# A change to a kernel

A Trainium2 kernel in raw Bass for eight cores. Each change is traced through the code before it is run; then its result is given, and at the end why.

## The inputs

From the reference program:

~~~python
kernel_name = 'mk_hybrid_d1_jaxref_r8_df8f11'
~~~

The reference program's inputs, by name, type and shape, before any split over the cores:

~~~text
L0_attn_a_x: float32 [4, 1024, 128]
L0_attn_a_w_qkv: float32 [128, 384]
L0_attn_a_w_out: float32 [128, 128]
L0_attn_a_b_out: float32 [128]
L0_attn_a_gamma: float32 [128]
L0_attn_a_beta: float32 [128]
L0_attn_b_norm_w: float32 [128]
L0_attn_b_skip_w: float32 [256, 128]
L0_attn_b_in_w: float32 [256, 128]
L0_attn_b_conv_w: float32 [256, 1, 4]
L0_attn_b_conv_b: float32 [256]
L0_attn_b_wd1: float32 [64, 256]
L0_attn_b_wd2: float32 [256, 64]
L0_attn_b_wd2_b: float32 [256]
L0_attn_b_wb: float32 [16, 256]
L0_attn_b_wc: float32 [16, 256]
L0_attn_b_A_log: float32 [256, 16]
L0_attn_b_W_D: float32 [256]
L0_attn_b_out_w: float32 [128, 256]
L0_ffn_w_router: float32 [128, 8]
L0_ffn_fc1_w: float32 [8, 128, 256]
L0_ffn_fc2_w: float32 [8, 128, 128]
L0_ffn_gate_w: float32 [128, 256]
L0_ffn_up_w: float32 [128, 256]
L0_ffn_down_w: float32 [256, 128]
~~~

## The kernel

This version passes the check below. Parts that the changes do not touch are left out, as marked.

~~~python
from contextlib import ExitStack
import concourse.bass as bass
from concourse import mybir
F32 = mybir.dt.float32
F32R = mybir.dt.float32r
BF16 = mybir.dt.bfloat16
ALU = mybir.AluOpType
ACT = mybir.ActivationFunctionType
AX_X = mybir.AxisListType.X
CORES = 8
BATCHES, S, D = 4, 1024, 128
P = 128
TB = S // P
HALF = S // 2
HALVES = S // HALF
CT = HALF // P
H, HD = 16, 8
HG = 4
GROUPS = H // HG
STRIP = P // HG
TERMS = STRIP // HD
E, TOPK, I = 8, 2, 128
# ... lines 23 to 25 left out
MT = ME // P
# ... lines 27 to 29 left out
KERN_EPS = 1e-6
# ... lines 31 to 34 left out
class Chain:
    def __init__(self, sem):
        self.sem, self.n = sem, 0
    def did(self, ins):
        ins.then_inc(self.sem, 1)
        self.n += 1
    def wait(self, eng):
        eng.wait_ge(self.sem, self.n)
class Tokens:
    def __init__(self, nc, ctx, name):
        sb = lambda n, s: ctx.enter_context(nc.sbuf_tensor(f"{name}_{n}", s, F32))
        sem = lambda n: ctx.enter_context(nc.semaphore(f"{name}_{n}"))
# ... lines 47 to 49 left out
        self.step = Chain(sem("steps"))
    def take(self, dve, tiles, src):
        for t in tiles:
            self.step.did(dve.bn_stats(self.stats[:, t], src(t)))
        self.step.wait(dve)
        for t in tiles:
            self.step.did(dve.bn_aggr(self.moments[:, t], self.stats[:, t]))
        self.step.wait(dve)
        r = slice(tiles[0], tiles[-1] + 1)
        dve.tensor_scalar(self.var_eps[:, r], self.moments[:, r, 1], LN_EPS, None, ALU.add).then_inc(self.var_ready, 1)
# ... lines 60 to 67 left out
BLOCKS = HALVES * GROUPS
# ... lines 69 to 81 left out
FIRST = ("k", 0, 0), ("q", 0, 0)
COMPACT = ("k", 1), ("k", 0), ("q", 0), ("q", 1)
# ... lines 84 to 86 left out
def misc_tasks():
    tasks = {m: ("compact", which, half) for (which, half), m in zip(COMPACT, COMPACT_AT) if m is not None}
    for b in range(BLOCKS - 1):
        tasks[(b + 1) * TB + (1 if b + 1 == GROUPS else 6)] = ("turn", b)
# ... lines 91 to 95 left out
def attention(nc, k, a, ff):
    with ExitStack() as ctx:
        sb = lambda n, s, d=F32: ctx.enter_context(nc.sbuf_tensor("att_" + n, s, d))
        pb = lambda n, w: ctx.enter_context(nc.psum_tensor("att_" + n, [P, w], F32))
        sem = lambda n: ctx.enter_context(nc.semaphore("att_" + n))
        tokens = Tokens(nc, ctx, "att_in")
        w_qk = {"q": sb("w_q", [P, GROUPS, P]), "k": sb("w_k", [P, GROUPS, P])}
# ... lines 103 to 106 left out
        two_terms = sb("two_terms", [P, len(COMPACT), 2, HALF], F32R)
        w_heads, w_first = ({which: sb(f"w_{part}_{which}", [P, P]) for which in "qk"} for part in ("heads", "first"))
# ... lines 109 to 116 stand in the diff
        weights_loaded, rows_loaded = sem("weights_loaded"), sem("rows_loaded")
        xn_ready, xn_turned, xnT_ready = sem("xn_ready"), sem("xn_turned"), sem("xnT_ready")
        projected, high_ready, first_split = sem("projected"), sem("high_ready"), sem("first_split")
        strips_loaded = [sem(f"strips_loaded{n}") for n in range(len(SPREAD_SETS))]
# ... lines 121 to 127 stand in the diff
        tasks = misc_tasks()
        weights_total, rows_total = 3 * 16, HG * TERMS * 16
# ... lines 130 to 134 left out
        def wait_split(eng, which, g, half):
            if (which, g, half) in FIRST:
                eng.wait_ge(first_split, FIRST.index((which, g, half)) + 1)
# ... lines 138 to 143 stand in the diff
                src = a["x"][halves[h]].rearrange("(t p) d -> p t d", p=P)
                sp.dma_start(k.x[:, tiles[h][0]:tiles[h][-1] + 1], src).then_inc(k.x_loaded[h], 16)
            for j in range(HG):
                for term in range(TERMS):
                    rows = a["low_rows"][j * STRIP + term * HD:j * STRIP + (term + 1) * HD]
                    sp.dma_start(low_rows[j * STRIP + term:(j + 1) * STRIP:TERMS], rows).then_inc(rows_loaded, 16)
            sp.wait_ge(weights_loaded, weights_total)
            def spread_strips(n, g, spread):
                which, half = COMPACT[n]
                heads = slice(g * STRIP, (g + 1) * STRIP)
                for part, ready in enumerate((high_ready, first_split)):
                    sp.wait_ge(ready, len(FIRST) + n + 1)
                    for term in STRIP_TERMS[which][part]:
                        sp.dma_start(qk[which][term::TERMS, g, halves[half]].bitcast(F32),
                                     two_terms[heads, n, part].bitcast(F32)).then_inc(strips_loaded[spread], 16)
            for spread, spreads in enumerate(SPREAD_SETS):
                if spread == len(SPREAD_SETS) - 1:
                    for dst, name in ((k.b_out, "b_out"), (k.gamma, "gamma"), (k.beta, "beta"), (k.before, "before")):
                        sp.dma_start(dst[:, :], a[name].broadcast_to([P, a[name].shape[1]])).then_inc(k.consts_loaded, 16)
# ... lines 163 to 166 left out
        @block.gpsimd
        def _(pool):
# ... lines 169 to 178 left out
            def spread_parts():
                pool.wait_ge(k.ident_loaded, 16)
                pool.tensor_copy(k.ident_b[:, :], k.ident[:, :]).then_inc(k.spread_ready, 1)
                pool.wait_ge(k.consts_loaded, k.consts_total)
                pool.tensor_copy(k.spread[:, :, :], k.part_rows[:, :].unsqueeze(2).broadcast_to([P, E, P])).then_inc(k.spread_ready, 1)
            pool.wait_ge(weights_loaded, weights_total)
            for which in "kq":
                once = w_qk[which][:, :, :].rearrange("p g (j r) -> p g j r", j=HG)[:, :, :, 0:HD]
                pool.tensor_copy(w_heads[which][:, :].rearrange("p (g j r) -> p g j r", g=GROUPS, j=HG), once).then_inc(ones_set, 1)
# ... lines 188 to 190 left out
            pool.tensor_tensor(k.xn[:, :, :], xn[:, :, :], over(k.b_out), ALU.add).then_inc(k.xn_kept, 1)
            pool.tensor_tensor(k.x[:, :, :], k.x[:, :, :], over(k.beta), ALU.add).then_inc(k.beta_added, 1)
# ... lines 193 to 197 left out
            for t in range(MC):
                pool.tensor_tensor(k.conv_w[:, t], k.in_w[:, :], k.conv_w[:, t], ALU.mult).then_inc(k.made_ready, 1)
            pool.tensor_tensor(k.w_d_diag[:, :, :], k.ident[:, :].unsqueeze(1).broadcast_to([P, MT, P]),
                               k.w_d[:, :].unsqueeze(2).broadcast_to([P, MT, P]), ALU.mult).then_inc(k.w_d_ready, 1)
            pool.wait_ge(k.exp_a, 1)
            pool.tensor_scalar(k.neg_a[:, :, :], k.neg_a[:, :, :], -1.0, 1.0, ALU.mult, ALU.mult).then_inc(k.neg_a_ready, 1)
# ... lines 204 to 207 left out
        def _(act):
            act.dma_start(k.ident[:, :], a["ident"]).then_inc(k.ident_loaded, 16)
# ... lines 210 to 212 left out
            def v_out(h):
# ... lines 214 to 216 left out
                act.copy(out, v_place[h].rearrange("p (t h d) -> p t h d", t=CT, d=HD)).then_inc(v_ready, 1)
# ... lines 218 to 223 left out
            def o_out(b):
                act.wait_ge(valued, (b + 1) * TB)
                if b >= 2:
                    act.wait_ge(o_turned, b - 1)
                act.copy(oT[:, b % 2], psO[:, :]).then_inc(o_copied, 1)
# ... lines 229 to 231 left out
            def compact_high(n):
                act.wait_ge(projected, len(FIRST) + n + 1)
                act.copy(two_terms[:, n, 0], psM[:, :]).then_inc(high_ready, 1)
# ... lines 235 to 258 left out
        def _(dve):
# ... lines 260 to 271 left out
            for which, g, _ in FIRST:
                terms = w_qk[which][:, g].rearrange("p (j t c) -> p j c t", j=HG, t=TERMS)
                dve.tensor_copy(w_first[which][:, :].rearrange("p (j c t) -> p j c t", j=HG, t=TERMS), terms).then_inc(xn_ready, 1)
            dve.wait_ge(rows_loaded, rows_total)
            def split(n):
                which, g, half = FIRST[n]
                low = 2 + low_of[which]
                dve.wait_ge(high_ready, n + 1)
                dve.scalar_tensor_tensor(out=qk[which][:, g, halves[half]], in0=high[:, n].bitcast(F32),
                                         scalar=low_rows[:, low:low + 1], in1=first_place[n],
                                         op0=ALU.mult, op1=ALU.add).then_inc(first_split, 1)
            def compact_low(n):
                dve.wait_ge(high_ready, len(FIRST) + n + 1)
                dve.tensor_tensor(two_terms[:, n, 1], psM[:, :], two_terms[:, n, 0].bitcast(F32), ALU.subtract).then_inc(first_split, 1)
# ... lines 286 to 288 left out
            def relu(q):
                u, j = divmod(q, 2)
                dve.wait_ge(scored, q + 1)
                if u >= W_RING:
# ... lines 293 to 323 stand in the diff
                pe.wait_ge(xn_ready, TB + 1 + [at[0] for at in FIRST].index(which))
                return pe.matmul(out, w_first[which][:, :], xnT[:, halves[half]], start=True, stop=True)
            def project_heads(which, half):
                pe.wait_ge(ones_set, 3)
                return pe.matmul(psM[:, :], w_heads[which][:, :], xnT[:, halves[half]], start=True, stop=True)
# ... lines 329 to 337 left out
            for h in range(HALVES):
                pe.wait_ge(xn_ready, (h + 1) * CT)
                for t in tiles[h]:
                    mm = pe.transpose(scores[0][:, t * P:(t + 1) * P], xn[:, t], k.ident[:, :])
                mm.then_inc(xn_turned, 1)
            pe.wait_ge(weights_loaded, weights_total)
            for n, (which, g, half) in enumerate(FIRST):
                pe.wait_ge(xnT_ready, half + 1)
                project(which, g, half, first_place[n]).then_inc(projected, 1)
# ... lines 347 to 350 left out
            def score(m):
                half, g, kt = m // (GROUPS * TB), m // TB % GROUPS, m % TB
                wait_split(pe, "q", g, half)
                wait_split(pe, "k", g, kt // CT)
                for pair in range(2):
# ... lines 356 to 362 left out
                    for j in range(2):
# ... lines 364 to 366 left out
                        pe.matmul(scores[u % RING][:, halves[j]], qk["k"][r, g, kt * P:(kt + 1) * P],
                                  qk["q"][r, g, halves[half]], start=True, stop=True).then_inc(scored, 1)
            def values(m):
                g, kt, b = m // TB % GROUPS, m % TB, m // TB
                if kt == 0:
                    pe.wait_ge(v_ready, HALVES)
                    if b:
                        pe.wait_ge(o_copied, b)
                for j in range(HG):
                    wait_relu(pe, 4 * m + j)
# ... lines 377 to 387 stand in the diff
            free, turned = (first_split, len(FIRST) + 1), 0
            for m in range(STEPS):
                if m + 1 < STEPS:
                    score(m + 1)
                if m in tasks:
                    pe.wait_ge(*free)
                    kind, *which = tasks[m]
                    if kind == "compact":
# ... lines 396 to 402 stand in the diff
                        if which[0] == "turn_heads":
                            pe.wait_ge(o_done, GROUPS)
                        ff.pe_stages[which[0]](pe, 0)
# ... lines 406 to 412 stand in the diff
RING_H = 3
NEXT = dict(turn_heads=-1, heads_out=-1, project_heads=-1, out_sum=0, out_stats=0, out_scale=0, out_root=0, add_normed=1,
            in_stats=2, in_root=2, in_norm=3, turn_xn=3, xn_out=4, xn_low=4, route=4, compare=5, rank=6, take=7,
            tanh=8, shares=8, turn_parts=8, parts_out=9)
class Experts:
    def __init__(self, nc, k, ctx, name, first_tile, chunks, after_attention):
        sb = lambda n, s, d=F32: ctx.enter_context(nc.sbuf_tensor(name + "_" + n, s, d))
        sem = lambda n: ctx.enter_context(nc.semaphore(name + "_" + n))
        self.nc, self.k, self.name, self.first_tile, self.chunks, self.after_attention = nc, k, name, first_tile, chunks, after_attention
        self.in_tokens = Tokens(nc, ctx, name + "_in")
        self.xn = sb("xn", [P, CT, D])
        self.xnT = [sb("xnT_" + n, [P, chunks, HALF], F32R) for n in ("high", "low")]
# ... lines 425 to 428 left out
        self.parts, self.partsT = sb("parts", [P, CT, P], BF16), sb("partsT", [P, chunks, HALF], BF16)
        self.parts_zeroed, self.step = sem("parts_zeroed"), Chain(sem("steps"))
# ... lines 431 to 451 left out
    def zero_parts(self, pool):
        pool.memset(self.parts[:, :, :], 0.0).then_inc(self.parts_zeroed, 1)
# ... lines 454 to 457 left out
    def add_normed(self, pool, c):
# ... lines 459 to 461 left out
        for j, t in enumerate(self.tiles(c)):
            pool.tensor_scalar(yn[:, j], yn[:, j], self.out_tokens.rstd[:, t:t + 1], 1.0, ALU.mult, ALU.mult).then_inc(self.yn_ready, 1)
        pool.wait_ge(self.yn_ready, (c + 1) * CT)
        pool.wait_ge(self.k.beta_added, 1)
        pool.tensor_tensor(x, x, yn[:, :, :], ALU.add).then_inc(self.x_added, 1)
    def heads_out(self, act, c):
        act.wait_ge(self.heads_turned, c + 1)
        act.copy(self.headsT[:, :], self.psX[:, :]).then_inc(self.headsT_ready, 1)
    def xn_out(self, act, c):
        act.wait_ge(self.xn_turned, c + 1)
        act.copy(self.xnT[0][:, c], self.psX[:, :]).then_inc(self.xnT_ready, 1)
# ... lines 473 to 475 left out
    def parts_out(self, act, c):
        act.wait_ge(self.parts_turned, c + 1)
        act.copy(self.partsT[:, c], self.psX[:, 0:HALF // 2].bitcast(BF16)).then_inc(self.partsT_ready, 1)
    def out_sum(self, dve, c):
        dve.wait_ge(self.k.xn_kept, 1)
        dve.wait_ge(self.heads_projected, c + 1)
        dve.tensor_tensor(self.y[:, :, :], self.psY[:, :].rearrange("p (t d) -> p t d", d=D), self.chunk(self.k.xn, c), ALU.add).then_inc(self.y_taken, 1)
# ... lines 483 to 485 left out
    def out_scale(self, dve, c):
# ... lines 487 to 489 left out
        for j, t in enumerate(self.tiles(c)):
            dve.scalar_tensor_tensor(out=self.yn[:, j], in0=self.y[:, j], scalar=self.out_tokens.moments[:, t, 0:1], in1=self.k.gamma[:, :],
                                     op0=ALU.subtract, op1=ALU.mult).then_inc(self.scaled_ready, 1)
# ... lines 493 to 502 left out
    def xn_low(self, dve, c):
        dve.wait_ge(self.xnT_ready, c + 1)
        dve.tensor_tensor(self.xnT[1][:, c], self.psX[:, :], self.xnT[0][:, c].bitcast(F32), ALU.subtract).then_inc(self.xn_low_ready, 1)
# ... lines 506 to 513 left out
    def rank_experts(self, dve, c):
        above, equal, step = self.above[:, :, :, :], self.equal[:, :, :, :], self.step
        before = self.k.before[:, :].rearrange("p (a b) -> p a b", a=E).unsqueeze(1).broadcast_to([P, CT, E, E])
        dve.wait_ge(self.k.consts_loaded, self.k.consts_total)
        step.wait(dve)
        step.did(dve.tensor_tensor(equal, equal, before, ALU.mult))
        step.wait(dve)
        step.did(dve.tensor_tensor(above, above, equal, ALU.add))
        step.wait(dve)
        step.did(dve.tensor_reduce(self.rank[:, :, :], above, AX_X, ALU.add))
    def take_experts(self, dve, c):
        step = self.step
        step.wait(dve)
        step.did(dve.tensor_scalar(self.taken[:, :, :], self.rank[:, :, :], TOPK - 0.5, None, ALU.is_lt))
        step.wait(dve)
        step.did(dve.tensor_tensor(self.taken_logit[:, :, :], self.logit[:, :, :], self.taken[:, :, :], ALU.mult))
        step.wait(dve)
        step.did(dve.tensor_reduce(self.logit_sum[:, :], self.taken_logit[:, :, :], AX_X, ALU.add))
        step.wait(dve)
        dve.scalar_tensor_tensor(out=self.margin[:, :, :], in0=self.logit_sum[:, :].unsqueeze(2).broadcast_to([P, CT, E]),
                                 scalar=-0.5, in1=self.logit[:, :, :], op0=ALU.mult, op1=ALU.add).then_inc(self.margin_ready, 1)
    def split_shares(self, dve, c):
        step, share, rest, parts = self.step, self.share[:, :, :], self.rest[:, :, :], self.parts
# ... lines 537 to 539 left out
        step.wait(dve)
        step.did(dve.tensor_tensor(share, share, self.taken[:, :, :], ALU.mult))
        step.wait(dve)
# ... lines 543 to 545 left out
        step.wait(dve)
        step.did(dve.tensor_tensor(rest, share, parts[:, :, 0:E], ALU.subtract))
        step.wait(dve)
        step.did(dve.tensor_copy(parts[:, :, E:2 * E], rest))
        step.wait(dve)
# ... lines 551 to 570 left out
    def turn_xn(self, pe, c):
# ... lines 572 to 576 left out
        for j in range(CT):
            mm = pe.transpose(self.psX[:, j * P:(j + 1) * P], self.xn[:, j], self.k.ident[:, :])
# ... lines 579 to 588 left out
    def turn_parts(self, pe, c):
        pe.wait_ge(self.k.spread_ready, 2)
        pe.wait_ge(self.parts_ready, c + 1)
        pe.wait_ge(self.xn_low_ready, c + 1)
# ... lines 593 to 599 stand in the diff
            pb = lambda n: ctx.enter_context(nc.psum_tensor(self.name + "_" + n, [P, HALF], F32))
            sem = lambda n: ctx.enter_context(nc.semaphore(self.name + "_" + n))
            silu, hidden = sb("silu", [P, 2, HALF]), sb("hidden", [P, RING_H, HALF])
            hidden_high, hidden_low = sb("hidden_high", [P, RING_H, HALF], F32R), sb("hidden_low", [P, RING_H, HALF], F32R)
            oT = sb("oT", [P, HALF])
            psP, psG = [pb("psP0"), pb("psP1")], [pb("psG0"), pb("psG1")]
            psC, psO = pb("psC"), pb("psO")
            self.psX, self.psY = pb("psX"), pb("psY")
            p_ready, g_ready, c_ready = sem("p_ready"), sem("g_ready"), sem("c_ready")
# ... lines 609 to 616 stand in the diff
                    for s in range(NE):
                        if not stages_first:
                            body(c, s)
                        if c + 1 < chunks:
# ... lines 621 to 627 left out
            def out_place(c, more):
                return ((psG[0], psP[0]) if beside and c == chunks - 1 else (self.psY, self.psX))[more]
            def down_total(c):
                return (c + 1) * NE + len(parts_of(c, NE - 1)) - 1
            def parts_of(c, s):
                if (c, s) == (chunks - 1, NE - 1):
                    return [(slice(part * HALF // 2, (part + 1) * HALF // 2), part) for part in range(2)]
                return [(slice(0, HALF), 0)]
            def ahead(c, s, by):
                n = c * NE + s + by
                return divmod(n, NE) if n < chunks * NE else None
            if out is not None:
                @block.sync
                def _(sp):
                    stores = [(c, cols, more) for c in range(chunks) for cols, more in parts_of(c, NE - 1)]
                    for c, cols, more in stores:
                        sp.wait_ge(o_added, c + 1 + more)
# ... lines 645 to 647 left out
            if beside is not None:
                @block.sync
                def _(sp):
                    beside.at(sp, "sp", 0)
            LAST_LOW_ON_DVE = out is not None
            def low_signal(c, s, more):
                if LAST_LOW_ON_DVE and (c, s) == (chunks - 1, NE - 1):
                    return hidden_ready, chunks * NE + len(parts_of(c, s)) + more
# ... lines 656 to 660 left out
                    eng.tensor_tensor(hidden_low[:, n % RING_H, cols], hidden[:, n % RING_H, cols], hidden_high[:, n % RING_H, cols].bitcast(F32),
                                      ALU.subtract).then_inc(low_signal(c, s, more)[0], 1)
# ... lines 663 to 671 stand in the diff
                    if beside and c == chunks - 1:
                        beside.at(pool, "pool", s)
                each_expert(pool, self.pool_stages, body)
            @block.scalar
            def _(act):
# ... lines 677 to 690 left out
                def body(c, s):
# ... lines 692 to 694 left out
                    if beside and c == chunks - 1:
                        beside.at(act, "act", s)
                    if s == NE - 1:
                        if c:
                            act.wait_ge(o_turned, c)
                        act.wait_ge(down_done, down_total(c))
                        for cols, _ in parts_of(c, s):
                            act.copy(oT[:, cols], psO[:, cols]).then_inc(o_copied, 1)
# ... lines 703 to 714 left out
            def _(dve):
                def hide(c, s):
                    n = c * NE + s
                    for cols, more in parts_of(c, s):
                        dve.wait_ge(silu_ready, n + 1 + more)
                        if s >= SHARED:
                            m = c * E + s - SHARED
                            dve.wait_ge(c_ready, m + 1)
                            dve.tensor_tensor(silu[:, s % 2, cols], silu[:, s % 2, cols], psC[:, cols], ALU.mult).then_inc(shared_out, 1)
# ... lines 724 to 727 left out
                        dve.tensor_tensor(hidden[:, n % RING_H, cols], silu[:, s % 2, cols], psG[s % 2][:, cols], ALU.mult).then_inc(hidden_ready, 1)
                def body(c, s):
                    if ahead(c, s, 2):
                        hide(*ahead(c, s, 2))
                    if beside and c == chunks - 1:
                        beside.at(dve, "dve", s)
                    if s == NE - 1:
                        if LAST_LOW_ON_DVE and c == chunks - 1:
                            low_out(dve, c, s)
                        for cols, more in parts_of(c, s):
                            x = self.chunk(k.x, c)[:, cols.start // P:cols.stop // P]
                            dve.wait_ge(o_turned, c + 1 + more)
                            dve.tensor_tensor(x, x, out_place(c, more)[:, cols].rearrange("p (t d) -> p t d", d=D), ALU.add).then_inc(o_added, 1)
# ... lines 741 to 746 stand in the diff
                    self.xn_low(dve, 0)
                    self.compare(dve, 0)
                    self.rank_experts(dve, 0)
# ... lines 750 to 754 left out
            @block.tensor
            def _(pe):
                pe.wait_ge(k.w_low_ready, len(k.ffn_split))
                pe.wait_ge(k.spread_ready, 2)
                def up(c, s):
                    n, e = c * NE + s, ORDER[s]
                    pe.wait_ge(self.xn_low_ready, c + 1)
                    if n >= 2:
                        pe.wait_ge(hidden_ready, n - 1)
                    x = [half[:, c] for half in self.xnT]
                    self.product(pe, psP[s % 2][:, :], [w[:, e, 0:I] for w in w1], x).then_inc(p_ready, 1)
                    self.product(pe, psG[s % 2][:, :], [w[:, e, I:2 * I] for w in w1], x).then_inc(g_ready, 1)
# ... lines 767 to 773 left out
                def down(c, s):
                    n, e = c * NE + s, ORDER[s]
                    if s == 0 and c:
                        pe.wait_ge(o_copied, c)
# ... lines 778 to 783 left out
                def turn_out(c):
                    pe.wait_ge(self.logit_taken, min(c + 2, chunks))
                    if c:
                        pe.wait_ge(o_added, c)
                    for cols, more in parts_of(c, NE - 1):
                        pe.wait_ge(o_copied, c + 1 + more)
                        for j in range(cols.start // P, cols.stop // P):
                            mm = pe.transpose(out_place(c, more)[:, j * P:(j + 1) * P], oT[:, j * P:(j + 1) * P], k.ident[:, :])
                        mm.then_inc(o_turned, 1)
# ... lines 793 to 795 left out
                def body(c, s):
                    if ahead(c, s, 2):
                        share_out(*ahead(c, s, 2))
                    if ahead(c, s, 3):
                        up(*ahead(c, s, 3))
                    down(c, s)
                    if beside and c == chunks - 1:
                        beside.at(pe, "pe", s)
                    if s == NE - 1:
# ... lines 805 to 812 stand in the diff
                    self.turn_xn(pe, 0)
                    warm(WARM_LOW)
                    self.route(pe, 0)
                    up(0, 0)
                    up(0, 1)
                up(0, 2)
                if not first_done:
# ... lines 820 to 823 left out
BANKS = 3
# ... lines 825 to 852 left out
class StateSpace:
    BESIDE = dict(take=0, root=1, normalise=1, turn=2, xT_out=3, convolve0=3, convolve1=4,
                  channels0=5, channels1=5, lower=5, low_out=6, raise_z=6, magnitude=7, soften=8, make_delta=8, suffix=9)
    def __init__(self, nc, k, ctx, experts):
        sb = lambda n, s, d=F32: ctx.enter_context(nc.sbuf_tensor("ssm_" + n, s, d))
        sem = lambda n: ctx.enter_context(nc.semaphore("ssm_" + n))
        self.nc, self.k, self.experts = nc, k, experts
# ... lines 860 to 866 left out
        self.step = Chain(sem("steps"))
# ... lines 868 to 879 left out
    def take(self, dve, h):
        step, r, var = self.step, self.rows[h], self.moments[:, self.rows[h], 1]
        for t in self.tiles[h]:
            step.did(dve.bn_stats(self.stats[:, t], self.k.x[:, t]))
        step.wait(dve)
        for t in self.tiles[h]:
            step.did(dve.bn_aggr(self.moments[:, t], self.stats[:, t]))
        step.wait(dve)
        dve.tensor_scalar(self.squares[:, 0, r], var, LN_EPS, None, ALU.add).then_inc(self.squares_ready, 1)
        dve.tensor_scalar(self.squares[:, 1, r], var, 1.0 + LN_EPS, LN_EPS * LN_EPS, ALU.mult, ALU.add).then_inc(self.squares_ready, 1)
        dve.tensor_scalar(self.neg_mean[:, r], self.moments[:, r, 0], -1.0, None, ALU.mult).then_inc(self.squares_ready, 1)
    def root(self, pool, h):
        r = self.rows[h]
        pool.wait_ge(self.squares_ready, 3 * (h + 1))
        half = self.k.minus_half[:, :].rearrange("p (a t) -> p a t", a=2)
        pool.tensor_tensor(self.roots[:, :, r], self.squares[:, :, r], half, ALU.pow).then_inc(self.roots_ready, 1)
# ... lines 896 to 903 left out
    def normalise(self, pool, h):
        pool.wait_ge(self.roots_ready, h + 1)
        if h:
            pool.wait_ge(self.turned, h)
        for j, t in enumerate(self.tiles[h]):
            self.scaled(pool, self.xr[:, j], t, 1).then_inc(self.xr_ready, 1)
    def turn(self, pe, h, psT):
        pe.wait_ge(self.xr_ready, (h + 1) * CT)
        for j in range(CT):
            mm = pe.transpose(psT[:, j * P:(j + 1) * P], self.xr[:, j], self.k.ident[:, :])
        mm.then_inc(self.turned, 1)
# ... lines 915 to 949 left out
    def load_b(self, sp, i):
        h, n = UNITS[i]
        row = FEED_PLACE[i] % ROWS
        sp.dma_start(self.b_all[:, row], self.k.bc_rows[n:n + 1, self.halves[h]].broadcast_to([P, HALF])).then_inc(self.b_loaded[row], 16)
# ... lines 954 to 969 left out
    def make_delta(self, dve, h, psZ):
        dve.wait_ge(self.soft_ready, (h + 1) * SOFT_STEPS)
        for e in range(MT):
            dve.scalar_tensor_tensor(out=self.delta[:, e, self.halves[h]], in0=psZ[e][:, :], scalar=0.0, in1=self.soft[:, e],
                                     op0=ALU.max, op1=ALU.add).then_inc(self.delta_ready, 1)
    def add_up(self, dve):
        first = self.halves[0]
        dve.wait_ge(self.suffix_set, 1 + MT)
        for e in range(MT):
            dve.wait_ge(self.delta_ready, e + 1)
            later = self.delta[:, e, first]
            dve.tensor_tensor_scan(self.suffix[:, e, HALF - 2::-1], self.one[:, 0:1].broadcast_to([P, HALF - 1]), later[:, HALF - 1:0:-1],
                                   0.0, ALU.mult, ALU.add).then_inc(self.suffix_ready, 1)
            dve.scalar_tensor_tensor(out=self.dx[:, e, first], in0=self.delta[:, e, first], scalar=self.k.keep[:, 0:1],
                                     in1=self.xs[:, e, first], op0=ALU.mult, op1=ALU.mult).then_inc(self.dx_ready, 1)
    def feed_on_pool(self, pool, i):
# ... lines 986 to 989 left out
        pool.tensor_tensor(self.feed[:, i % SSM_RING], self.dx[:, :, cols], b, ALU.mult).then_inc(self.pool_feed, 1)
    def feed_own(self, dve):
        cols = self.halves[HALVES - 1]
        for e in range(MT):
            dve.wait_ge(self.delta_ready, (HALVES - 1) * MT + e + 1)
            dve.tensor_tensor(self.dx[:, e, cols], self.delta[:, e, cols], self.xs[:, e, cols], ALU.mult).then_inc(self.dx_ready, 1)
    def at(self, eng, name, s):
        ff = self.experts
        psX, psY = ff.psX, ff.psY
        here = [stage for stage in self.BESIDE if self.BESIDE[stage] == s]
        if name == "dve":
            if "take" in here:
# ... lines 1002 to 1005 left out
                eng.wait_ge(ff.o_added, 1)
# ... lines 1007 to 1016 left out
        if name == "pe":
            if "turn" in here:
                eng.wait_ge(ff.partsT_ready, ff.chunks)
                self.turn(eng, 0, psX)
            if "convolve0" in here:
                eng.wait_ge(ff.o_added, 1)
                eng.wait_ge(ff.logit_taken, ff.chunks)
# ... lines 1024 to 1030 left out
        if name == "act":
            if "xT_out" in here:
                self.xT_out(eng, 0, psX)
            if "channels0" in here:
                self.channels_out(eng, 0, 0, psY)
            if "channels1" in here:
                self.channels_out(eng, 0, 1, psX)
            if "low_out" in here:
                self.low_out(eng, 0, psY)
            if "magnitude" in here:
                eng.preload_act_table_set("natural_log_exp_and_others")
                self.magnitude(eng, 0, (psX, psY))
# ... lines 1043 to 1048 left out
    def run(self):
        nc, k, xs, xT, halves = self.nc, self.k, self.xs, self.xT, self.halves
        delta, dx, feed, suffix = self.delta, self.dx, self.feed, self.suffix
        with ExitStack() as ctx:
            sb = lambda n, s, d=F32: ctx.enter_context(nc.sbuf_tensor("ssm_" + n, s, d))
            pb = lambda n: ctx.enter_context(nc.psum_tensor("ssm_" + n, [P, HALF], F32))
            sem = lambda n: ctx.enter_context(nc.semaphore("ssm_" + n))
            resid, gate = sb("resid", [P, CT, D]), sb("gate", [P, MT, HALF])
            c_all = sb("c_all", [P, ROWS, HALF])
# ... lines 1058 to 1064 stand in the diff
            dx_turned, b_columns = sb("dx_turned", [P, CT, ME]), sb("b_columns", [P, CT, MN])
            scaled = sb("scaled", [P, 2, CT, ME])
            sbuf_decay = [suffix[:, e] for e in range(MT)] + [dx[:, e, halves[0]] for e in range(MT)]
            own_turned, own_ready = sem("own_turned"), sem("own_ready")
            resid_ready, resid_added, skip_done, gate_ready = sem("resid_ready"), sem("resid_added"), sem("skip_done"), sem("gate_ready")
            c_loaded, spread_done = [sem(f"c_loaded{n}") for n in range(ROWS)], sem("spread_done")
# ... lines 1071 to 1077 stand in the diff
            channels = [slice(e * P, (e + 1) * P) for e in range(MT)]
            def wait_feed(eng, i):
                eng.wait_ge({"pool": pool_feed, "dve": dve_feed}[FEED_BY[i]], FEED_PLACE[i] + 1)
            def decay_place(i, e):
# ... lines 1082 to 1085 left out
                return psD[at % BANKS][:, :], IN_PSUM[at - BANKS] if at >= BANKS else None
# ... lines 1087 to 1094 left out
            def feed_on_dve(dve, i):
# ... lines 1096 to 1102 left out
                dve.tensor_tensor(feed[:, i % SSM_RING], dx[:, :, halves[h]], b, ALU.mult).then_inc(dve_feed, 1)
# ... lines 1104 to 1107 left out
            def multiply_out(pool, n):
# ... lines 1109 to 1114 left out
                pool.tensor_tensor(part_place(n), state[:, OWN_AT[n] % SSM_RING], c, ALU.mult).then_inc(pool_out, 1)
            @block.sync
            def _(sp):
# ... lines 1118 to 1120 left out
                def load_c(n):
                    if n >= ROWS:
                        wait_out(sp, n - ROWS)
                    sp.dma_start(c_all[:, n % ROWS], k.bc_rows[MN + n:MN + n + 1, halves[own]].broadcast_to([P, HALF])).then_inc(c_loaded[n % ROWS], 16)
# ... lines 1125 to 1135 left out
            def _(pool):
# ... lines 1137 to 1139 left out
                pool.tensor_tensor(self.shift[:, r], self.neg_mean[:, r], self.roots[:, 1, r], ALU.mult).then_inc(self.roots_ready, 1)
                def residual():
# ... lines 1142 to 1145 left out
                    pool.tensor_tensor(own_x, own_x, resid[:, :, :], ALU.add).then_inc(resid_added, 1)
# ... lines 1147 to 1155 left out
            @block.scalar
            def _(act):
# ... lines 1158 to 1170 left out
                def scale_feed(i):
# ... lines 1172 to 1175 left out
                        act.wait_ge(own_turned, COLUMNS + DX_PARTS + (place - 1) * MT)
                    for t in range(CT):
# ... lines 1178 to 1183 stand in the diff
                    if j == AT_DECAY["xT_out"]:
                        self.xT_out(act, own, psT)
# ... lines 1186 to 1196 left out
                    if j == AT_DECAY["columns"]:
                        act.wait_ge(own_turned, COLUMNS)
                        act.copy(b_columns[:, :, :], psX[0][:, 0:CT * MN].rearrange("p (t n) -> p t n", t=CT)).then_inc(own_ready, 1)
# ... lines 1200 to 1212 left out
            def _(dve):
# ... lines 1214 to 1216 left out
                def shrink(i):
                    n = UNITS[i][1]
                    for e in range(MT):
                        j = i * MT + e
                        dve.wait_ge(decay_ready, j + 1)
                        dve.scalar_tensor_tensor(out=feed[:, i % SSM_RING, e], in0=decay_place(i, e)[0], scalar=1.0, in1=feed[:, i % SSM_RING, e],
                                                 op0=ALU.mult, op1=ALU.mult, accum_out=carry[:, n, e:e + 1]).then_inc(walked, 1)
                def scan(i):
                    n = UNITS[i][1]
                    for e in range(MT):
# ... lines 1227 to 1234 left out
                        dve.tensor_tensor_scan(state[:, i % SSM_RING, e], decay_place(i, e)[0], made, carry[:, n, e:e + 1], ALU.mult, ALU.add).then_inc(walked, 1)
                        if not OUT_ON_POOL[n]:
                            dve.wait_ge(walked, j + 1)
                            dve.wait_ge(c_loaded[n % ROWS], (n // ROWS + 1) * 16)
                            dve.tensor_tensor(part_place(n)[:, e], state[:, i % SSM_RING, e], c_all[:, n % ROWS], ALU.mult).then_inc(dve_out, 1)
                self.take(dve, own)
                dve.wait_ge(self.xT_ready, 1)
                dve.tensor_scalar(xT[:, own, 0:PAD], xT[:, 0, HALF:], k.keep[:, 0:1], None, ALU.mult).then_inc(self.halo_ready, 1)
                for i in range(len(UNITS)):
                    if i == AT_UNIT["make_delta"]:
# ... lines 1245 to 1257 left out
                for e in range(MT):
                    dve.wait_ge(gate_ready, e + 1)
                    dve.wait_ge(y_summed, e + 1)
                    dve.tensor_tensor(y[:, e], psY[e][:, :], gate[:, e], ALU.mult).then_inc(y_ready, 1)
                dve.wait_ge(resid_added, 1)
                for e in range(MT):
                    dve.wait_ge(out_done, e + 1)
                    if e:
                        dve.wait_ge(out_added, e)
                    dve.tensor_tensor(own_x, own_x, psOut[e][:, :].rearrange("p (t d) -> p t d", d=D), ALU.add).then_inc(out_added, 1)
# ... lines 1268 to 1362 left out
def build_program(nc, a, out):
    with ExitStack() as ctx:
        sb = lambda n, s, d=F32: ctx.enter_context(nc.sbuf_tensor(n, s, d))
        sem = lambda n: ctx.enter_context(nc.semaphore(n))
        k = Names()
        k.x, k.xn, k.heads = (sb(n, [P, TB, D]) for n in ("x", "xn", "heads"))
        k.w_out = sb("w_out", [P, D])
        k.b_out, k.gamma, k.beta = sb("b_out", [P, D]), sb("gamma", [P, D]), sb("beta", [P, D])
        k.ident, k.ident_b = sb("ident", [P, P]), sb("ident_b", [P, P], BF16)
        k.minus_half = sb("minus_half", [P, TB])
        k.before = sb("before", [P, E * E])
# ... lines 1374 to 1393 left out
        def load_weights(early):
# ... lines 1395 to 1410 left out
            def load_ssm_weights(sp):
                tiles = lambda name: a[name].rearrange("(t p) c -> p t c", p=P)
                sp.wait_ge(k.zeroed, 2)
                for dst, src in ((k.norm_w[:, :], a["norm_w"]), (k.skip_w[:, :], a["skip_w"]), (k.in_w[:, :], a["in_w"]),
                                 (k.conv_w[:, :, :], a["conv_w"].unsqueeze(0).broadcast_to([P, MC, ME])),
# ... lines 1416 to 1418 left out
                                 (k.conv_b[:, :], a["conv_b"]), (k.w_d[:, :], a["W_D"]), (k.keep[:, :], a["keep"])):
# ... lines 1420 to 1432 stand in the diff
    import numpy as np
    g = {n.replace("L0_attn_a_", "a_").replace("L0_attn_b_", "b_").replace("L0_ffn_", "f_"): np.asarray(v) for n, v in inp.items()}
    qkv = g["a_w_qkv"].reshape(D, H, 3, HD)
    strips = lambda w: np.tile(w[:, :, None, :], (1, 1, TERMS, 1)).reshape(D, GROUPS, P)
# ... lines 1437 to 1446 left out
    term = np.arange(P) % STRIP // HD
    low = np.stack([term % 2 == 1, term >= 2], axis=1).astype(np.float32)
    r["low_rows"] = np.concatenate([low, -low], axis=1)
    r["ident"] = np.eye(P, dtype=np.float32)
# ... lines 1451 to 1474 left out
~~~

## The check

Each version is built for the chip and then run in the instruction-level simulator with its race detector on. The run must end, and the outputs must be finite and agree with the reference within bounds. A version can fail by a data race, a semaphore race, a deadlock, NaN or inf, wrong values, a read of memory that it has not written, or a refusal by the build. The simulator fills memory that was never written with NaN and refuses most reads of bytes that still belong to an earlier tile.

## Change 1, to the kernel above

~~~diff
--- before.py
+++ after.py
@@ -109,8 +109,7 @@
         qk = {"q": sb("q", [P, GROUPS, S], F32R), "k": sb("k", [P, GROUPS, S], F32R)}
         v_in = sb("v_in", [P, TB, H * VW + STRIP - VW])
         w = sb("w", [P, W_RING, 2, HALF])
-        oT = sb("oT", [P, 2, HALF])
-        den, inv_den = sb("den", [P, CT, HG]), sb("inv_den", [P, CT, HG])
+        oT, den, inv_den = k.oT, k.den, k.inv_den
         scores = [pb(f"scores{j}", 2 * HALF) for j in range(RING)]
         psO, psM = pb("psO", HALF), pb("psM", HALF)
         ones_set = sem("ones_set")
@@ -121,7 +120,7 @@
         v_projected, v_ready = sem("v_projected"), sem("v_ready")
         scored, act_relu, dve_relu, valued = sem("scored"), sem("act_relu"), sem("dve_relu"), sem("valued")
         o_copied, o_turned, o_steps, o_done = sem("o_copied"), sem("o_turned"), sem("o_steps"), sem("o_done")
-        block = ctx.enter_context(nc.Block())
+        block = k.block
         ff.psX = ff.psY = psM
         halves = [slice(h * HALF, (h + 1) * HALF) for h in range(HALVES)]
         tiles = [list(range(h * CT, (h + 1) * CT)) for h in range(HALVES)]
@@ -138,6 +137,23 @@
             else:
                 spread = [(COMPACT.index((which, half)), g) in spreads for spreads in SPREAD_SETS].index(True)
                 eng.wait_ge(strips_loaded[spread], len(SPREAD_SETS[spread]) * TERMS * 16)
+        step = Chain(o_steps)
+        def normalise(dve, b):
+            t = psM[:, :].rearrange("p (t h c) -> p t h c", t=CT, h=HG)
+            dve.wait_ge(o_turned, b + 1)
+            step.did(dve.tensor_scalar(den[:, :, :], t[:, :, :, HD], KERN_EPS, None, ALU.add))
+            step.wait(dve)
+            step.did(dve.reciprocal(inv_den[:, :, :], den[:, :, :]))
+            step.wait(dve)
+            half, g = b // GROUPS, b % GROUPS
+            out = k.heads[:, half * CT:(half + 1) * CT, g * HG * HD:(g + 1) * HG * HD].rearrange("p t (h d) -> p t h d", d=HD)
+            dve.tensor_tensor(out, t[:, :, :, 0:HD], inv_den[:, :, :].unsqueeze(3).broadcast_to([P, CT, HG, HD]),
+                              ALU.mult).then_inc(o_done, 1)
+        def turn(pe, b):
+            pe.wait_ge(o_copied, b + 1)
+            for t in range(CT):
+                mm = pe.transpose(psM[:, t * P:(t + 1) * P], oT[:, b % 2, t * P:(t + 1) * P], k.ident[:, :])
+            mm.then_inc(o_turned, 1)
         @block.sync
         def _(sp):
             for h in range(HALVES):
@@ -293,31 +309,18 @@
                     dve.wait_ge(valued, (u - W_RING) // 2 + 1)
                 dve.tensor_scalar(w[:, u % W_RING, j], scores[u % RING][:, halves[j]], SCALE, 0.0,
                                   ALU.mult, ALU.max).then_inc(dve_relu, 1)
-            step = Chain(o_steps)
-            def normalise(b):
-                t = psM[:, :].rearrange("p (t h c) -> p t h c", t=CT, h=HG)
-                dve.wait_ge(o_turned, b + 1)
-                step.did(dve.tensor_scalar(den[:, :, :], t[:, :, :, HD], KERN_EPS, None, ALU.add))
-                step.wait(dve)
-                step.did(dve.reciprocal(inv_den[:, :, :], den[:, :, :]))
-                step.wait(dve)
-                half, g = b // GROUPS, b % GROUPS
-                out = k.heads[:, half * CT:(half + 1) * CT, g * HG * HD:(g + 1) * HG * HD].rearrange("p t (h d) -> p t h d", d=HD)
-                dve.tensor_tensor(out, t[:, :, :, 0:HD], inv_den[:, :, :].unsqueeze(3).broadcast_to([P, CT, HG, HD]),
-                                  ALU.mult).then_inc(o_done, 1)
             for m in range(STEPS + 1):
                 for q in range(4 * m, 4 * m + 4):
                     if q < 2 * PAIRS and not ON_ACT[q]:
                         relu(q)
                 kind, *what = tasks.get(m - 1, ("",))
                 if kind == "turn":
-                    normalise(*what)
+                    normalise(dve, *what)
                 if kind == "compact":
                     compact_low(COMPACT.index(tuple(what)))
                 for stage in ff.dve_stages:
                     if FIRST_CHUNK[stage] == m:
                         ff.dve_stages[stage](dve, 0)
-            normalise(BLOCKS - 1)
         @block.tensor
         def _(pe):
             def project(which, g, half, out):
@@ -377,11 +380,6 @@
                     mm = pe.matmul(psO[j * STRIP:(j + 1) * STRIP, :], v_in[:, kt, (g * HG + j) * VW:(g * HG + j) * VW + STRIP], w[:, (2 * m + j // 2) % W_RING, j % 2],
                                    start=(kt == 0), stop=(kt == TB - 1))
                 mm.then_inc(valued, 1)
-            def turn(b):
-                pe.wait_ge(o_copied, b + 1)
-                for t in range(CT):
-                    mm = pe.transpose(psM[:, t * P:(t + 1) * P], oT[:, b % 2, t * P:(t + 1) * P], k.ident[:, :])
-                mm.then_inc(o_turned, 1)
             release = {"turn_heads": (ff.headsT_ready, 1), "project_heads": (ff.y_taken, 1), "turn_xn": (ff.xn_low_ready, 1),
                        "route": (ff.logit_taken, 1), "turn_parts": (ff.partsT_ready, 1)}
             score(0)
@@ -396,7 +394,7 @@
                         project_heads(*which).then_inc(projected, 1)
                         free = first_split, len(FIRST) + COMPACT.index(tuple(which)) + 1
                     elif kind == "turn":
-                        turn(*which)
+                        turn(pe, *which)
                         turned += 1
                         free = o_done, turned
                     else:
@@ -406,7 +404,13 @@
                         free = release[which[0]]
                 values(m)
             pe.wait_ge(*free)
-            turn(BLOCKS - 1)
+        def last_turn(pe):
+            turn(pe, BLOCKS - 1)
+        def last_normalise(dve):
+            normalise(dve, BLOCKS - 1)
+        def last_heads(pe):
+            pe.wait_ge(o_done, BLOCKS)
+        return last_turn, last_normalise, last_heads
 ORDER = tuple(range(E, NE)) + tuple(range(E))
 SHARED = NE - E
 WARM, WARM_LOW = 18, 7
@@ -593,7 +597,7 @@
         for j in range(CT):
             mm = pe.transpose(self.psX[:, j * P // 2:(j + 1) * P // 2].bitcast(BF16), self.parts[:, j], self.k.ident_b[:, :])
         mm.then_inc(self.parts_turned, 1)
-    def run(self, first_done, out=None, beside=None):
+    def run(self, first_done, out=None, beside=None, last_block=None):
         nc, k, chunks, after_attention = self.nc, self.k, self.chunks, self.after_attention
         with ExitStack() as ctx:
             sb = lambda n, s, d=F32: ctx.enter_context(nc.sbuf_tensor(self.name + "_" + n, s, d))
@@ -609,8 +613,9 @@
             silu_ready, shared_out, hidden_ready = sem("silu_ready"), sem("shared_out"), sem("hidden_ready")
             high_ready, low_ready, down_done = sem("high_ready"), sem("low_ready"), sem("down_done")
             o_copied, o_turned, o_added = sem("o_copied"), sem("o_turned"), sem("o_added")
-            self.o_added = o_added
-            block = ctx.enter_context(nc.Block())
+            self.o_added, self.o_copied = o_added, o_copied
+            block = k.block
+            last_turn, last_normalise, last_heads = last_block or (None, None, None)
             w1, w2 = k.w1_parts, k.w2_parts
             def each_expert(eng, stages, body, stages_first=False):
                 for c in range(chunks):
@@ -663,9 +668,9 @@
             @block.gpsimd
             def _(pool):
                 if not first_done:
-                    self.zero_parts(pool)
                     for stage in self.pool_stages:
                         self.pool_stages[stage](pool, 0)
+                    self.zero_parts(pool)
                 def body(c, s):
                     if not LAST_LOW_ON_DVE or (c, s) != (chunks - 1, NE - 1):
                         low_out(pool, c, s)
@@ -741,6 +746,7 @@
                 dve.wait_ge(k.consts_loaded, k.consts_total)
                 if first_done:
                     hide(0, 0)
+                    last_normalise(dve)
                 else:
                     self.in_stats(dve, 0)
                     self.in_norm(dve, 0)
@@ -805,8 +811,10 @@
                         turn_out(c)
                 if first_done:
                     up(0, 0)
+                    last_turn(pe)
+                    up(0, 1)
+                    last_heads(pe)
                     self.turn_heads(pe, 1)
-                    up(0, 1)
                     self.project_heads(pe, 1)
                 else:
                     warm(WARM)
@@ -1058,7 +1066,7 @@
             state = sb("state", [P, SSM_RING, MT, HALF])
             carry = sb("carry", [P, MN, MT])
             part = sb("part", [P, PARTS_OUT, MT, HALF])
-            psD, psX = [pb(f"psD{j}") for j in range(BANKS)], [pb(f"psX{j}") for j in range(5)]
+            psX, psD = [pb(f"psX{j}") for j in range(5)], [pb(f"psD{j}") for j in range(BANKS)]
             psT, psC, psL, psZ = psX[0], psX[1:3], psX[1], psX[2:4]
             psY, psF, psB, psOut, psK = psX[0:2], psX[2:4], psX[4], psD[0:2], psD[1:3]
             early_place = [psX[4], psX[3], psX[4], psX[3]] + [psX[4]] * (len(EARLY_SPREADS) - 4)
@@ -1071,7 +1079,7 @@
             decay_ready, dve_feed, pool_feed = sem("decay_ready"), sem("dve_feed"), self.pool_feed
             walked, carried, pool_out, dve_out, summed = sem("walked"), sem("carried"), sem("pool_out"), sem("dve_out"), sem("summed")
             y_summed, y_ready, out_done, out_added = sem("y_summed"), sem("y_ready"), sem("out_done"), sem("out_added")
-            block = ctx.enter_context(nc.Block())
+            block = k.block
             own = HALVES - 1
             y = delta[:, :, halves[0]]
             own_x = k.x[:, self.rows[own]]
@@ -1178,6 +1186,7 @@
                         ins = act.mul(scaled[:, place % 2, t], dx_turned[:, t], b_columns[:, t, n:n + 1])
                     ins.then_inc(own_ready, 1)
                 act.wait_ge(k.neg_a_ready, 1)
+                act.wait_ge(self.experts.o_copied, self.experts.chunks + 1)
                 for j in range(len(UNITS) * MT):
                     if j == AT_DECAY["normalise"]:
                         self.normalise_own(act, own)
@@ -1420,13 +1429,16 @@
                     sp.dma_start(dst, src).then_inc(k.ssm_weights_loaded, 16)
             k.load_ffn_weights, k.load_ssm_weights = load_ffn_weights, load_ssm_weights
         k.consts_total, k.ffn_weights_total, k.ssm_weights_total = 5 * 16, 7 * 16, 14 * 16
+        k.block = ctx.enter_context(nc.Block())
         with ExitStack() as ff1_place:
             ff1 = Experts(nc, k, ff1_place, "ffn1", 0, HALVES, True)
+            k.oT, k.den, k.inv_den = (ff1_place.enter_context(nc.sbuf_tensor("att_" + n, s, F32)) for n, s in (
+                ("oT", [P, 2, HALF]), ("den", [P, CT, HG]), ("inv_den", [P, CT, HG])))
             with ExitStack() as early:
                 load_weights(early)
-                attention(nc, k, a, ff1)
+                last_block = attention(nc, k, a, ff1)
             ssm = StateSpace(nc, k, ff1_place, ff1)
-            ff1.run(True, beside=ssm)
+            ff1.run(True, beside=ssm, last_block=last_block)
             ssm.run()
         Experts(nc, k, ctx, "ffn2", (HALVES - 1) * CT, 1, False).run(False, out=out)
 def layout(inp):
~~~

### Trace

1. The hunks, in the diff's order.
- `oT`, `den`, `inv_den` of `attention` become `k.oT`, `k.den`, `k.inv_den`.
- `block` becomes `k.block`.
- `normalise(dve, b)`, `turn(pe, b)` and `step = Chain(o_steps)` move to the level of `attention`.
- DVE loses `normalise(BLOCKS - 1)`. PE loses `turn(BLOCKS - 1)`, and its calls gain an engine argument.
- Three closures are returned.
- `Experts.run` takes `last_block`, publishes `self.o_copied` and uses `k.block`.
- `zero_parts` moves behind the pool stages.
- DVE calls `last_normalise` after `hide(0, 0)`. PE runs `up(0,0)`, `last_turn`, `up(0,1)`, `last_heads`, `turn_heads(1)`, `project_heads(1)`.
- In `StateSpace.run`, `psX` is allocated before `psD`, the block is shared, and ACT waits on `o_copied >= chunks + 1`.
- `build_program` opens one block and places the three SBUF tensors in `ff1_place`.

2. Shapes of the moved tensors. `oT` is [128, 2, 512] F32, 4096 bytes per partition. `den` and `inv_den` are [128, 4, 4], 64 bytes each. They now outlive `attention`, so the expert and state-space phases carry 4224 more bytes. The total cannot be formed, because most allocations are left out. Contents: ACT writes `oT[:, b % 2]`, and the last b = 7 uses slot 1. They are allocated before `attention` is called, so every name exists at first use.

3. Does the deferred turn read `oT` after reuse? `last_turn` waits `o_copied >= 8`, the copy of block 7. Nothing printed in `Experts.run` allocates over `k.oT`, since it stays in `ff1_place`; the experts' own `oT` is a separate tensor. This closes on the placement line.

4. PSUM at the first seam. If RING is 3, `scores` holds banks 0-5, `psO` 6, `psM` 7, filling the eight banks. The experts then get psP 0, 1; psG 2, 3; psC 4; psO 5; psX 6; psY 7. `up(0,0)` writes banks 0 and 2. Could ACT or DVE still be reading scores? `values(m)` on PE runs `wait_relu(pe, 4 * m + j)` for every m, so the last score reads are complete before the last value matmuls. Closed for `up(0,1)` on banks 1 and 3 too.

5. Bank 7. `last_turn` writes `psM` after attention's final `pe.wait_ge(*free)`, so the previous tenant has been read. DVE waits `o_turned >= 8`, then reads `psM` into `den` and into the heads. PE waits `o_done >= 8` in `last_heads` before `turn_heads(1)` on bank 6 and `project_heads(1)` on bank 7. Bank 6 was attention's `psO`, whose last ACT copy produced `o_copied` 8. The read of `k.heads` by `turn_heads(1)` also follows `o_done` 8. No collision on this path.

6. Is there a cycle? DVE stops in `hide(0, 0)` until `silu_ready >= 1`. That needs ACT, which needs `up(0,0)`, and PE issues `up(0,0)` before `last_turn`. `up(0,0)` needs `xn_low_ready >= 1`, which chunk 0 produced inside attention. DVE then reaches `last_normalise`; PE has already issued `last_turn` and `up(0,1)`, neither of which needs `o_done`. For n = 1 the test `n >= 2` is false, so `up(0,1)` waits on no hide. No cycle in the printed lines.

7. Chain counts. Each `normalise` adds two to `o_steps` and waits for that total. The eight calls keep Python order on DVE, so the one shared `Chain` passes 2, 4, ..., 16. The completion waits for `den` and `inv_den` remain.

8. SBUF at the first seam, with no block end between phases. `silu` and `hidden` can lie over attention's `w`, `v_in` or `qk`. ACT's first silu follows `p_ready`. The Trainium skill's TensorE page says matmuls complete in program order, so attention's PE reads are over. Pool's read of `xn` ends with `xn_kept`; `out_sum(0)` on DVE waits for it and heads the chunk-0 chain that ends in `xn_low_ready`. The early weight area is guarded by PE's wait on `k.w_low_ready`. The visible accesses close. The SP part of `beside.at` is left out.

9. Attention's semaphores `o_copied`, `o_turned`, `o_steps`, `o_done` belong to its inner `ctx`, yet the closures use them after that stack closes. Could their numbers be given to new semaphores or cleared? `psM` is likewise used past its context, but by step 5 its bank is accounted for. For semaphores the result depends on how the builder releases them. The Trainium skill does not say; it states only 256 hardware semaphores per core. No printed line shows a clear or a reuse, so this remains open as a risk.

10. PSUM at the second seam. State space now has psX 0-4 and psD 5-7. ACT's decays write psD, over the experts' psO (5), psX (6), psY (7). Bank 5: ACT itself made the last copies. With chunks = 2 they raise `o_copied` to 2 + 1 = 3, since the last expert has two parts. The new wait asks exactly 3, on increments issued earlier by ACT, so it is met. Banks 6 and 7 served the first-half stages beside the experts. `add_up` waits `delta_ready >= e + 1` before it gives `suffix_ready`; the first-half decays' own waits are left out.

11. The last expert output sits in psG[0] and psP[0], banks 2 and 0. DVE adds them before `self.take(dve, own)`. The own-half transpose into `psT`, bank 0, needs `xr_ready`, which follows `squares_ready` and `roots_ready` from that take. Ordered. Early spreads use banks 4 and 3, formerly psC and psG[1]; their readers are `hide` calls, whose products feed the PE downs issued earlier. The exact waits in `down` are left out.

12. SBUF at the second seam. `c_all` may cover `hidden`. `load_c` has no ring wait for the first rows; it reads `k.bc_rows` for the own half. Those rows come from own-half work, which follows the final DVE adds, but SP's own waits are left out. `resid` and `gate` writers are partly left out too. No printed write precedes its old readers.

13. Third seam. The final DVE adds read `psOut`, banks 5 and 6. The second experts' `turn_xn` writes bank 6 after normalised tokens, which come from DVE statistics behind those adds. `warm(WARM)` runs earlier on PE; its bank is left out. With the old psD-first order `psOut` would be banks 0 and 1, while now it avoids 0-4.

14. `zero_parts` used to come first on Pool. Without the block's end, that memset could overtake users of the old memory. It now stands behind all chunk-0 pool stages. The stage list is left out; if it holds the root stage, which needs DVE's `var_ready`, the memset falls behind the final own-half adds. Would a stage wait for the zeroing? `add_normed`, the pool stage that is printed, does not use `parts`. `parts` is first filled in `split_shares` on DVE, and nothing printed makes a pool stage depend on that.

15. Weighing. The riskiest new access is the deferred turn and normalisation in bank 7, closed by `pe.wait_ge(o_done, BLOCKS)` before `project_heads(1)`. No certain fault appears. The ranked doubts are semaphore lifetime past attention's stack (a semaphore race or hang), an unordered overlay in left-out lines (a data race), then SBUF space from the 4224 added bytes. The forecast is a pass, with moderate confidence.

Verdict before the run: it passes the check (chance of passing: 68 in 100).

### Result

The version failed with a data race.

~~~text
RaceCondition: Single-core race (core 0)
READ(x) without proper synchronization with prior op WRITE(x) which is DVE instruction #313, but this READ is only synchronized with DVE instructions through #308.
Prior Instruction I-3005 : DVE TensorTensor wait:S[ffn1_o_turned]>=2 out=[dt.float32@x_set+512:[[1024, 128], [1, 256]]] in=[dt.float32@x_set+512:[[1024, 128], [1, 256]], dt.float32@ffn1_psG0_set:[[512, 128], [1, 256]]] op=AluOpType.add  update:S[ffn1_o_added]++1
Current Instruction I-3879 : DVE BNStats out=[dt.float32@ssm_stats_set+24:[[48, 128], [1, 6]]] in=[dt.float32@x_set+512:[[1024, 128], [1, 128]]]  update:S[ssm_steps]++1
~~~

## Trying a fix

The message names two DVE instructions. #313, the o_turned>=2 add of the last expert body (c=1, more=0), writes tiles 4 and 5 of `k.x`. `self.take(dve, own)` then reads tile 4 with BNStats, synchronized only through #308. Queue order does not make that write visible. `block = k.block` in `StateSpace.run` removed the block boundary that had separated them. This repair waits for all `o_added` increments: one for chunk 0 and two parts for chunk 1, hence `chunks + 1` = 3. Waiting before the take also covers the second part and leaves the experts' PE work unheld. The same slip stands at the next seam: the last `own_x` add increments `out_added`, no printed line waits for it, and `ffn2`'s `in_stats` likely reads those tiles.

~~~diff
--- before.py
+++ after.py
@@ -1247,4 +1247,5 @@
                             dve.wait_ge(c_loaded[n % ROWS], (n // ROWS + 1) * 16)
                             dve.tensor_tensor(part_place(n)[:, e], state[:, i % SSM_RING, e], c_all[:, n % ROWS], ALU.mult).then_inc(dve_out, 1)
+                dve.wait_ge(self.experts.o_added, self.experts.chunks + 1)
                 self.take(dve, own)
                 dve.wait_ge(self.xT_ready, 1)
@@ -1272,7 +1273,6 @@
                 for e in range(MT):
                     dve.wait_ge(out_done, e + 1)
-                    if e:
-                        dve.wait_ge(out_added, e)
                     dve.tensor_tensor(own_x, own_x, psOut[e][:, :].rearrange("p (t d) -> p t d", d=D), ALU.add).then_inc(out_added, 1)
+                    dve.wait_ge(out_added, e + 1)
             @block.tensor
             def _(pe):
~~~

Count 3 is reached only after both final expert adds, and DVE has issued them all before it waits, so the own-half statistics are ordered without a deadlock. The moved `out_added` wait still separates successive adds and now covers the last one before the second experts begin. No memory is added. The remaining risk is another access that relied on a block end, in left-out lines or an overlay; a pass is moderately likely. Chance of passing: 70 in 100.

The patched version passed the check.

The pass confirms that both waits build and leave no reported race; the patched version was not run on a chip. It cures the reported fault and keeps the shared block. The try names only the `block = k.block` of `StateSpace.run`; the change made the same replacement in `Experts.run`, whose block end used to come between the two reported instructions. DVE gives up queuing the own-half `bn_stats` behind unfinished adds. The `out_added` wait was not run alone, so it is not proven necessary: that `in_stats` reads those tiles is a guess at left-out lines. No further place to mend shows in the printed lines.

## Why change 1 failed

Queue order on one engine is not completion: a DVE read of bytes that an earlier DVE instruction wrote needs between them a wait that shows the write complete, an explicit drain or a block end. The rule shows in the checker's message and in the Trainium skill's VectorE page, which says the DRAIN does not make a same-engine read-after-write safe. Before the change, the end of the experts' own `nc.Block()` protected these lines.

On a chip the harm is unclear: the measured staleness vanished with one intervening DVE operation, and the second part's add stands between this pair (not run).

The trace in hindsight. Step 11 stopped short. It wrote "DVE adds them before `self.take(dve, own)`" and closed with "Ordered". For the PSUM bank that it was judging, the message does not contradict this, because the transpose waits on counts from DVE instructions behind the adds. For the `k.x` bytes, which the same adds write and the take reads, issue order is all there was, and the step never asked about them. Step 13 has the same gap: it uses "DVE statistics behind those adds" for a bank and does not ask whether those statistics read what the adds wrote.

The first instruction of the printed `take` is `step.did(dve.bn_stats(self.stats[:, t], self.k.x[:, t]))`, and `take` has no wait before it. The code beside it, such as `step.wait(dve)` between `bn_stats` and `bn_aggr`, already waits for results on its own engine.

Step 15 wrote "No certain fault appears", though this pair was printed. It ranked a data race second, but placed it in an unseen overlay. Step 9's semaphore doubt names closures that the patched version keeps, and that version passed in the simulator. The recounted sums hold: 4224 bytes, eight `normalise` calls, and `o_copied` at 3.

To carry over. When separate blocks are merged into one, list for every engine the last accesses before each old block end and the first accesses after it that touch the same bytes or PSUM bank, a read after a write on the same engine included. Require a completion wait, or for a pair on one engine an explicit drain, for each conflicting pair that the remaining waits do not already order; two matmuls or transposes of one row tile need neither.
